# A change to a kernel

A Trainium2 kernel in Tile for eight cores. Each change is traced through the code before it is run; then its result is given, and at the end why.

## The inputs

From the reference program:

~~~python
kernel_name = 'mk_prb_d2_jaxref_r8_426ccc'
~~~

The reference program's inputs, by name, type and shape, before any split over the cores:

~~~text
L0_attn_x: bfloat16 [8, 512, 128]
L0_attn_w_qkv: bfloat16 [128, 384]
L0_attn_w_out: bfloat16 [128, 128]
L0_attn_b_out: bfloat16 [128]
L0_ffn_w_gate: bfloat16 [352, 128]
L0_ffn_w_up: bfloat16 [352, 128]
L0_ffn_w_down: bfloat16 [128, 352]
L1_attn_Wq: bfloat16 [128, 128]
L1_attn_bq: bfloat16 [128]
L1_attn_Wk: bfloat16 [128, 128]
L1_attn_bk: bfloat16 [128]
L1_attn_Wv: bfloat16 [128, 128]
L1_attn_bv: bfloat16 [128]
L1_attn_Wo: bfloat16 [128, 128]
L1_attn_bo: bfloat16 [128]
L1_ffn_Wr1: bfloat16 [128, 32]
L1_ffn_br1: bfloat16 [32]
L1_ffn_Wr2: bfloat16 [32, 8]
L1_ffn_br2: bfloat16 [8]
L1_ffn_Ws1: bfloat16 [128, 512]
L1_ffn_bs1: bfloat16 [512]
L1_ffn_Ws2: bfloat16 [512, 128]
L1_ffn_bs2: bfloat16 [128]
L1_ffn_We1: bfloat16 [8, 128, 512]
L1_ffn_be1: bfloat16 [8, 512]
L1_ffn_We2: bfloat16 [8, 512, 128]
L1_ffn_be2: bfloat16 [8, 128]
~~~

## The kernel

This version passes the check below. Parts that the changes do not touch are left out, as marked.

~~~python
from concourse import mybir
import concourse.bass as bass
BF = mybir.dt.bfloat16
FH = mybir.dt.float16
F32 = mybir.dt.float32
U16 = mybir.dt.uint16
U32 = mybir.dt.uint32
I32 = mybir.dt.int32
ALU = mybir.AluOpType
# ... lines 10 to 15 stand in the diff
        "L0_attn_x": (ALL, None, None),
        "L0_ffn_w_gate": (ALL, None),
        "L0_ffn_w_up": (ALL, None),
# ... lines 19 to 36 stand in the diff
    def engine(self, name):
        sched = self
        class E:
            def __getattr__(self, method):
                def f(*a, **k):
                    sched.record(name, method, a, k)
# ... lines 43 to 48 left out
        ps, pn = dims[0]
# ... lines 50 to 54 left out
    def count(ap):
        n = 1
        for _, c in list(ap.ap)[1:]:
            n *= c
        return n
    def cost(self, eng, method, out, ins, k):
        n = self.count(out)
        if eng == "PE":
            c = n * 0.83 if n >= 32 else 25.0
            return c / 3 if "tile_position" in k else c
        src = [i for i in ins if self.count(i) > 1] or ins
        psum = any("PSUM" in str(i.space) for i in [out] + src)
        b2 = all(self.SIZE[i.dtype] == 2 for i in [out] + src)
        if eng == "ACT":
            return (61 + n if psum else 112 + n) / 1.2 + (90 if any(not isinstance(k.get(x, 0.0), float) for x in ("bias", "scale")) else 0)
        if eng == "DVE":
            if method == "reciprocal":
                return 66 + 6.4 * n
            if method in ("tensor_reduce", "bn_stats"):
                return 66 + max(self.count(i) for i in src) / 0.96
# ... lines 75 to 90 left out
    def record(self, eng, method, a, k):
        aps = [x for x in list(a) + list(k.values()) if hasattr(x, "ap") and hasattr(x, "tensor")]
        out = k.get("out", a[0] if a else None)
        ins = [x for x in aps if x is not out]
        fn = getattr(self.engines[eng], method)
        self.add(eng, lambda: fn(*a, **k), self.cost(eng, method, out, ins, k), ins, [out])
    def add(self, eng, call, cost, ins, outs, lat=0.0, sync=()):
        rr = [self.region(x) for x in ins]
        ww = [self.region(x) for x in outs]
        prev = self.ops[-1] if self.ops else None
        if eng == "PE" and prev is not None and prev.eng == "PE" and prev.key == (ww[0][0] if ww else None) and prev.key in self.pools:
            op = prev
            op.call = (lambda f, g: (lambda: (f(), g())))(op.call, call)
            op.cost += cost
        else:
# ... lines 106 to 111 stand in the diff
        for w, regs in ((False, rr), (True, ww)):
            for name, p0, p1, lo, hi in regs:
                if name in self.avail:
                    op.start = max(op.start, self.avail[name])
                h = self.hist.setdefault(name, [])
                for o, ow, q0, q1, l2, h2 in h:
                    if o is not op and (w or ow) and q0 < p1 and p0 < q1 and l2 < hi and lo < h2:
                        op.deps.add(o)
                if w:
                    h[:] = [e for e in h if not (p0 <= e[2] and e[3] <= p1 and lo <= e[4] and e[5] <= hi)]
                h.append((op, w, p0, p1, lo, hi))
                if name in self.pools:
                    if not any(name == s for s in op.slots):
                        op.slots.append(name)
# ... lines 126 to 139 stand in the diff
        for op in reversed(ops):
            op.level = op.cost + op.lat + max((s.level + (0 if s.eng == op.eng else self.HOP) for s in op.succ), default=0.0)
        nxt = {}
        queue = {}
        for op in ops:
            for nm in op.slots:
                if first[nm] is op:
                    queue.setdefault(self.pools[nm][0], []).append(nm)
        used = {}
        free_at = {}
        ndeps = {op: len(op.deps) for op in ops}
        ready = {e: [] for e in self.engines}
        for op in ops:
            if not ndeps[op]:
                ready[op.eng].append(op)
        t_eng = dict(self.free)
        out = []
        n = 0
        def slot_time(op):
            t = 0.0
            for nm in op.slots:
                if first[nm] is op:
                    tag, bufs = self.pools[nm]
                    f = free_at.setdefault(tag, [0.0] * bufs)
# ... lines 164 to 167 left out
        while n < len(ops):
            best = None
            for e, lst in ready.items():
                cand = []
                for op in lst:
# ... lines 173 to 183 stand in the diff
            t, op = best
            ready[op.eng].remove(op)
            for nm in op.slots:
                if first[nm] is op:
                    f = free_at[self.pools[nm][0]]
# ... lines 189 to 194 stand in the diff
                    free_at[self.pools[nm][0]].append(max(o.end for o in last[nm]) + self.HOP)
            out.append(op)
# ... lines 197 to 203 stand in the diff
        for op in out:
            op.call()
        self.free = t_eng
        self.ops = []
        self.hist = {}
        self.avail = {}
        return max(t_eng.values())
def kernel(tc, ins, outs):
    nc = tc.nc
    out = outs[0]
    ET = mybir.EngineType
    with (
# ... lines 216 to 222 stand in the diff
        def S_tile(shape=(128, 3, 512), dtype=F32):
            return sd.tile(pp.tile(list(shape), dtype, name="S", tag="S", bufs=2), "S", 2)
        def M_tile(shape, dtype=F32):
            return sd.tile(pp.tile(list(shape), dtype, name="m", tag="m", bufs=2), "m", 2)
        def W_tile(shape, dtype, name, bufs=2):
            return sd.tile(wp.tile(list(shape), dtype, name=name, bufs=bufs), "w" + name, bufs)
        queues = {"sync": [nc.sync, 1900.0], "scalar": [nc.scalar, 1900.0]}
        def load(t, out, in_, q="sync"):
            queues[q][1] += 600.0
            sd.avail[t.tensor.name] = queues[q][1]
            queues[q][0].dma_start(out=out, in_=in_)
        x_sb = cp.tile([128, 4, 128], BF, name="x_sb")
        xv = ins["L0_attn_x"][0, :, :].rearrange("(p c) d -> p c d", c=4)
        load(x_sb, x_sb[:], xv)
        wsh = cp.tile([128, 176], BF, name="wsh")
# ... lines 238 to 241 left out
        wqkv = cp.tile([128, 384], BF, name="wqkv")
        load(wqkv, wqkv[:], ins["L0_attn_w_qkv"][:, :])
        w_out = cp.tile([128, 128], BF, name="w_out")
        load(w_out, w_out[:], ins["L0_attn_w_out"][:, :])
        def bcast_load(name, n):
            t = cp.tile([128, n], BF, name="bc_" + name)
            load(t, t[:], ins[name][None, :].to_broadcast([128, n]))
            return t
        b_out = bcast_load("L0_attn_b_out", 128)
        w1raw = cp.tile([128, 4, 128], BF, name="w1raw")
        for i, n in enumerate(("Wq", "Wk", "Wv", "Wo")):
            load(w1raw, w1raw[:, i, :], ins["L1_attn_" + n][:, :])
        bqv = cp.tile([128, 2], BF, name="bqv")
        load(bqv, bqv[:, 0:1], ins["L1_attn_bq"][:, None])
        load(bqv, bqv[:, 1:2], ins["L1_attn_bv"][:, None])
        wr2 = cp.tile([32, 8], BF, name="wr2")
        load(wr2, wr2[:], ins["L1_ffn_Wr2"][:, :])
        br2 = bcast_load("L1_ffn_br2", 8)
        b2 = cp.tile([10, 128], BF, name="b2")
# ... lines 261 to 263 left out
        W1r = cp.tile([128, 9, 512], BF, name="W1r")
        W1l = cp.tile([128, 9, 512], BF, name="W1l")
        wr1r = cp.tile([128, 32], BF, name="wr1r")
        wr1l = cp.tile([128, 32], BF, name="wr1l")
        W2 = cp.tile([128, 9, 4, 128], BF, name="W2")
# ... lines 269 to 271 left out
        load(wr1l, wr1l[0:127, :], ins["L1_ffn_Wr1"][127:128, :].to_broadcast([127, 32]))
        z9 = cp.tile([9, 512], BF, name="z9")
        nc.gpsimd.memset(z9[:], 0.0)
        def load_moe():
            load(W1l, W1l[127:128, :, :], z9[:])
            load(W1r, W1r[0:127, 8, :], ins["L1_ffn_Ws1"][0:127, :])
            load(W1r, W1r[127:128, 8, :], ins["L1_ffn_bs1"][None, :])
            load(W1l, W1l[0:127, 8, :], ins["L1_ffn_Ws1"][127:128, :].to_broadcast([127, 512]))
            load(W2, W2[:, 8, :, :], ins["L1_ffn_Ws2"][:, :].rearrange("(p c) d -> p c d", c=4))
            load(W1r, W1r[127:128, 0:8, :], ins["L1_ffn_be1"][None, :, :])
            load(W1l, W1l[0:127, 0:8, :],
                              ins["L1_ffn_We1"][:, 127, :][None, :, :].to_broadcast([127, 8, 512]))
            for q in range(2):
                es = slice(4 * q, 4 * q + 4)
# ... lines 286 to 292 stand in the diff
        G.memset(ident[:], 1.0)
        G.affine_select(out=ident[:], in_=ident[:], compare_op=ALU.is_equal, fill=0.0, base=0,
                        pattern=[[-1, 128]], channel_multiplier=1)
        identh = cp.tile([128, 128], FH, name="identh")
        G.tensor_copy(identh[:], ident[:])
        hm = cp.tile([128, 4], F32, name="hm")
        hm3 = cp.tile([128, 4, 4], F32, name="hm3")
        G.memset(hm3[:], 1.0)
        G.affine_select(out=hm3[:], in_=hm3[:], compare_op=ALU.is_ge, fill=0.0, base=0,
                        pattern=[[-8, 4], [-32, 4]], channel_multiplier=1)
# ... lines 303 to 308 stand in the diff
        hqs = [cp.tile([128, 432], BF, name=f"hq{i}") for i in range(2)]
        xnbs = [cp.tile([128, 4, 128], FH, name=f"xnb{L}") for L in range(2)]
        def late_consts():
            G.memset(wsend[:], 0.0)
            G.memset(vaug[0][:].rearrange("p c h w -> p (c h w)"), 1.0)
            G.memset(hqs[0][:, 352:432], 0.0)
            G.memset(hqs[1][:, 352:432], 0.0)
        def later_consts():
            G.memset(vaug[1][:].rearrange("p c h w -> p (c h w)"), 1.0)
            G.memset(xnbs[1][:, :, 127:128], 1.0)
# ... lines 319 to 324 stand in the diff
            s = W_tile([P, nb], F32, name="s" + nm)
            r = W_tile([P, nb], F32, name="r" + nm)
            vt, tt, m_and, m_max, m_add = (
                (F32, BF, 0x7F80, 0x3F80, 0x0340) if wide else (FH, FH, 0x7C00, 0x3C00, 0x2600)
            )
            v = W_tile([P, n], vt, name="v" + nm)
            t = W_tile([P, n], tt, name="t" + nm) if wide else v
            e = W_tile([P, n], tt, name="e" + nm)
            hi = v[:].bitcast(U16)
            if wide:
                hi = hi.rearrange("p (n two) -> p n two", two=2)[:, :, 1]
            def p1():
                V.tensor_reduce(out=am[:], in_=g(src), axis=AX.X, op=ALU.max, apply_absolute_value=True)
                V.tensor_scalar(out=s[:], in0=am[:], scalar1=half / 6.0, scalar2=1e-12, op0=ALU.mult, op1=ALU.max)
                V.reciprocal(r[:], s[:])
            def p2():
                V.scalar_tensor_tensor(out=g(v[:]), in0=g(src), scalar=half * (1.0 - 2.0**-13),
                                       in1=r[:].unsqueeze(2).to_broadcast([P, nb, 16]), op0=ALU.mult, op1=ALU.mult)
                V.tensor_scalar(out=e[:].bitcast(U16), in0=hi, scalar1=m_and, scalar2=None, op0=ALU.bitwise_and)
                V.tensor_scalar(out=e[:].bitcast(U16), in0=e[:].bitcast(U16), scalar1=float(m_max),
# ... lines 345 to 352 stand in the diff
        rss = [W_tile([128, 4], F32, name=f"rs{L}") for L in range(2)]
        ves = [W_tile([128, 4], F32, name=f"ve{L}") for L in range(2)]
        xTs = [cp.tile([128, 512], FH, name=f"xT{L}") for L in range(2)]
        qTs = [cp.tile([128, 4, 512], BF, name=f"qT{L}") for L in range(2)]
        qcs = [cp.tile([128, 512], BF, name=f"qc{L}") for L in range(2)]
        kTs = [cp.tile([128, 512], BF, name=f"kT{L}") for L in range(2)]
        attns = [cp.tile([128, 4, 128], BF, name=f"attn{L}") for L in range(2)]
        aTs = [cp.tile([128, 512], BF, name=f"aT{L}") for L in range(2)]
        Ering = cp.tile([128, 96, 256], BF, name="Ering")
# ... lines 362 to 364 left out
        box = {}
        def cols(hf):
            return slice(256 * hf, 256 * hf + 256)
        def chs(hf):
            return slice(2 * hf, 2 * hf + 2)
        def ln_stats(L, hf):
            src = (x_sb, x1)[L]
            for c in (2 * hf, 2 * hf + 1):
                V.bn_stats(out=sts[L][:, c, :], in_=src[:, c, :])
            for c in (2 * hf, 2 * hf + 1):
                V.bn_aggr(out=mvs[L][:, c, :], in_=sts[L][:, c, :])
            V.tensor_scalar(out=ves[L][:, chs(hf)], in0=mvs[L][:, chs(hf), 1], scalar1=1e-5, scalar2=None, op0=ALU.add)
            G.tensor_tensor(out=rss[L][:, chs(hf)], in0=ves[L][:, chs(hf)], in1=neghalf[:], op=ALU.pow)
        def ln_apply(L, hf):
            src = (x_sb, x1)[L]
            n = 128 - L
            for c in (2 * hf, 2 * hf + 1):
                V.tensor_scalar(out=xnbs[L][:, c, 0:n], in0=src[:, c, 0:n], scalar1=mvs[L][:, c, 0:1],
                                scalar2=rss[L][:, c : c + 1], op0=ALU.subtract, op1=ALU.mult)
        def xT_half(L, hf):
            ps = M_tile([128, 256], FH)
            for c in range(2):
                T.transpose(ps[:, c * 128 : (c + 1) * 128], xnbs[L][:, 2 * hf + c, :], identh[:])
            V.tensor_copy(xTs[L][:, cols(hf)], ps[:])
        def wl(L, i):
            return wqkvh[:, 128 * i : 128 * i + 128] if L == 0 else w1T[:, i, :]
        def qk_half(L, hf, act=False):
            ps = M_tile([128, 2, 256])
# ... lines 393 to 402 stand in the diff
                o = (2 * hf + c) * 128
                T.matmul(ps[:, c, :], xTs[L][:, o : o + 128], wl(L, 2), start=True, stop=True)
            V.tensor_copy(vaug[L][:, chs(hf), :, 0:8], ps[:].rearrange("p c (h w) -> p c h w", w=8))
        tiles_u = []
        slot = {}
        last_tile = {}
        for L in range(2):
            us = [(L, 0, v, 2 * kp + k2, j) for kp in range(2) for v in range(4) for j in range(4) for k2 in range(2)]
            us += [(L, 1, v, 2 * kp + k2, j) for v in range(4) for kp in range(2) for j in range(4) for k2 in range(2)]
            for t in range(22):
# ... lines 413 to 416 left out
                tiles_u.append(tu)
        NT = len(tiles_u)
        stiles = {}
        def scores(n):
# ... lines 421 to 424 left out
            for k in range(2):
                for i in range(len(us) // 2):
                    L, hf, v, kc, j = us[2 * i + k]
                    r = slice(32 * j, 32 * j + 32)
                    T.matmul(s[:, i, 256 * k : 256 * k + 256], kTs[L][r, kc * 128 : (kc + 1) * 128],
                             qTs[L][r, v, cols(hf)], start=True, stop=True, tile_position=(32 * j, 0))
        def exp(n):
            s = stiles.pop(n)
# ... lines 433 to 435 left out
            A.activation(Ering[:, o : o + m, :].rearrange("p (i k) q -> p i (k q)", k=2), s[:, 0 : m // 2, :], AF.Exp, scale=SC)
        def av(L, hf, v):
            box["av", L, hf, v] = ps = M_tile([128, 2, 4, 9])
            for c in range(2):
                for j in range(4):
                    for kc in range(4):
                        T.matmul(ps[:, c, j, :], Ering[:, slot[L, hf, v, kc, j], c * 128 : (c + 1) * 128],
                                 vaug[L][:, kc, 4 * j + v, 0:9], start=kc == 0, stop=kc == 3)
        def norm(L, hf, v):
            ps = box.pop(("av", L, hf, v))
            rd = W_tile([128, 2, 4], F32, name="rd")
            V.reciprocal(rd[:], ps[:, :, :, 8])
            V.tensor_tensor(out=attns[L][:].rearrange("p c (j v w) -> p c j v w", v=4, w=8)[:, chs(hf), :, v, :],
                            in0=ps[:, :, :, 0:8], in1=rd[:].unsqueeze(3).to_broadcast([128, 2, 4, 8]), op=ALU.mult)
        def attn_T(L, hf):
# ... lines 451 to 463 stand in the diff
        V.tensor_copy(wqkvh[:], wqkv[:])
        ln_apply(0, 0)
        xT_half(0, 0)
        wq16 = cp.tile([128, 176], FH, name="wq16")
# ... lines 468 to 473 left out
        xT_half(0, 1)
        qk_half(0, 1)
        v_half(0, 1)
        for v in range(4):
# ... lines 478 to 486 stand in the diff
        wall = cp.tile([128, 8, 152], FH, name="wall")
        q1_, q2_, q3_ = quant_ops(xn32[:], xq[:], 128, 32, 1.0, "x", True)
        def w_T():
            p1 = M_tile([128, 160], FH)
            T.transpose(p1[:, 0:128], wq16[:, 0:128], identh[:])
            T.transpose(p1[0:48, 128:160], wq16[96:128, 128:176], identh[96:128, 96:128])
# ... lines 493 to 504 stand in the diff
                T.transpose(ps[:, c * 128 : (c + 1) * 128], xq[:, c * 128 : (c + 1) * 128], identh[:])
            V.tensor_copy(xqT[:], ps[:])
        hs = [cp.tile([128, 352], F32, name=f"hs{i}") for i in range(2)]
        hquant = [quant_ops(hs[c % 2][:], hqs[c % 2][:, 0:352], 128, 22, 0.5, "h", False) for c in range(4)]
        def gu_mm(c, hf):
            ps = box["g", c, hf] = M_tile([128, 2, 176])
            for a in range(2):
                T.matmul(ps[:, a, :].rearrange("p (r n) -> p r n", r=4), xqT[:, c * 128 : (c + 1) * 128],
                         wall[:, 4 * hf : 4 * hf + 4, 44 * a : 44 * a + 44], start=True, stop=True)
        def gu_act(c, hf):
            ps = box.pop(("g", c, hf))
            th = W_tile([128, 176], F32, name="th")
            A.activation(th[:], ps[:, 0, :], AF.Tanh, scale=0.5)
            V.scalar_tensor_tensor(out=th[:], in0=th[:], scalar=1.0, in1=ps[:, 0, :], op0=ALU.add, op1=ALU.mult)
            V.tensor_tensor(out=hs[c % 2][:, hf * 176 : hf * 176 + 176], in0=th[:], in1=ps[:, 1, :], op=ALU.mult)
        pieces = (0, 176, 128, 304)
        def h_T(c):
            ps = M_tile([128, 4, 128], BF)
# ... lines 523 to 529 stand in the diff
            for i in range(4):
                o = 88 + 32 * (i // 2) + i % 2
                T.matmul(po[:].rearrange("p (r h) -> p r h", r=8), hT[:, i, :], wall[:, :, o : o + 31 : 2],
                         start=i == 0, stop=i == 3)
            V.tensor_tensor(out=xr[:, c, :], in0=po[:], in1=xb[:, c, :], op=ALU.add)
        def w1_prep():
            wl32 = W_tile([128, 3], F32, name="wl32")
            G.tensor_copy(wl32[:], w1raw[:, 0:3, 127])
            w1h = W_tile([128, 4, 128], FH, name="w1h")
            for i in range(3):
                G.tensor_scalar(out=w1h[:, i, :], in0=w1raw[:, i, :], scalar1=wl32[:, i : i + 1], scalar2=None,
                                op0=ALU.subtract)
            G.tensor_copy(w1h[:, 3, :], w1raw[:, 3, :])
            G.tensor_copy(w1h[:, 0, 127:128], bqv[:, 0:1])
            G.tensor_copy(w1h[:, 2, 127:128], bqv[:, 1:2])
            box["w1h"] = w1h
        def w1_T():
            w1h = box.pop("w1h")
            ps = M_tile([128, 4, 128], FH)
            for i in range(4):
                T.transpose(ps[:, i, :], w1h[:, i, :], identh[:])
# ... lines 551 to 553 left out
        G.tensor_tensor(out=xb[:], in0=x_sb[:], in1=b_out[:].unsqueeze(1).to_broadcast([128, 4, 128]), op=ALU.add)
# ... lines 555 to 558 left out
        for c in range(4):
            for hf in range(2):
                gu_mm(c, hf)
                gu_act(c, hf)
            for f in hquant[c]:
# ... lines 564 to 569 stand in the diff
            exp(n)
            if exps:
                sd.order(exps[-1], sd.ops[-1])
            exps.append(sd.ops[-1])
            for L in range(2):
                for hf in range(2):
                    for v in range(4):
                        if last_tile[L, hf, v] == n:
# ... lines 578 to 583 stand in the diff
            ln_apply(1, hf)
            xT_half(1, hf)
            qk_half(1, hf)
            for v in range(4):
                mask(1, hf, v)
# ... lines 589 to 594 left out
        acc = cp.tile([128, 4, 128], F32, name="acc")
        wgt = cp.tile([128, 4, 10], F32, name="wgt")
        lg = cp.tile([128, 4, 8], F32, name="lg")
        r1 = cp.tile([32, 512], F32, name="r1")
        wr1h = cp.tile([128, 32], FH, name="wr1h")
        wr2f = cp.tile([32, 8], F32, name="wr2f")
        srt = cp.tile([128, 4, 8], F32, name="srt")
        idx = cp.tile([128, 4, 8], U32, name="idx")
        ex = cp.tile([128, 4, 8], F32, name="ex")
# ... lines 604 to 609 stand in the diff
            V.tensor_tensor(out=wr1h[:], in0=wr1r[:], in1=wr1l[:], op=ALU.subtract)
            V.tensor_copy(wr2f[:], wr2[:])
            ps = M_tile([32, 512])
            T.matmul(ps[:], wr1h[:], xTs[1][:], start=True, stop=True)
            V.tensor_scalar(out=r1[:], in0=ps[:], scalar1=0.0, scalar2=None, op0=ALU.max)
        def r_2():
            pl = M_tile([128, 4, 8])
            for c in range(4):
                T.matmul(pl[:, c, :], r1[:, c * 128 : (c + 1) * 128], wr2f[:], start=True, stop=True)
            V.tensor_tensor(out=lg[:], in0=pl[:], in1=br2[:].unsqueeze(1).to_broadcast([128, 4, 8]), op=ALU.add)
            for c in range(4):
                V.max(srt[:, c, :], lg[:, c, :])
            for c in range(4):
                V.max_index(idx[:, c, :], srt[:, c, :], lg[:, c, :])
            V.tensor_tensor(out=ex[:], in0=lg[:], in1=b8(srt[:, :, 0:1]), op=ALU.subtract)
        def r_3():
            A.activation(ex[:], ex[:], AF.Exp)
            V.tensor_reduce(out=sm[:], in_=ex[:], axis=AX.X, op=ALU.add)
            V.reciprocal(sm[:], sm[:])
            V.tensor_tensor(out=ex[:], in0=ex[:], in1=b8(sm[:].unsqueeze(2)), op=ALU.mult)
            V.tensor_tensor(out=ex[:], in0=ex[:], in1=b8(sm[:].unsqueeze(2)), op=ALU.subtract)
        def r_4():
            A.activation(ex[:], ex[:], AF.Exp, scale=0.5)
            idf = W_tile([128, 4, 2], F32, name="idf")
            V.tensor_copy(idf[:], idx[:, :, 0:2])
            m1 = W_tile([128, 4, 8], F32, name="m1")
            m2 = W_tile([128, 4, 8], F32, name="m2")
            iob = io8[:].unsqueeze(1).to_broadcast([128, 4, 8])
# ... lines 638 to 643 stand in the diff
            V.memset(wgt[:, :, 8:10], 1.0)
            V.tensor_tensor(out=wgt[:, :, 0:8], in0=ex[:], in1=b8(sm[:].unsqueeze(2)), op=ALU.mult)
            box["wb"] = wb = W_tile([128, 4, 10], BF, name="wb")
            V.tensor_copy(wb[:], wgt[:])
        def r_5():
            ps = M_tile([10, 4, 128], BF)
            wb = box.pop("wb")
            for c in range(4):
                T.transpose(ps[:, c, :], wb[:, c, :], ident[:])
            V.tensor_copy(wT[:], ps[:])
        def r_6():
            po = M_tile([128, 4, 128])
# ... lines 656 to 677 stand in the diff
                T.matmul(s[:, ic // 2, (ic % 2) * 256 : (ic % 2) * 256 + 256],
                         W1h[:, e, :].rearrange("p (q c) -> p c q", c=4)[:, ic, :], xTs[1][:, cols(hf)], start=True, stop=True)
        def hid_act(hf, e):
# ... lines 681 to 714 stand in the diff
~~~

## The check

Each version is built for the chip and then run in the instruction-level simulator with its race detector on. The run must end, and the outputs must be finite and agree with the reference within bounds. A version can fail by a data race, a semaphore race, a deadlock, NaN or inf, wrong values, a read of memory that it has not written, or a refusal by the build. The simulator fills memory that was never written with NaN and refuses most reads of bytes that still belong to an earlier tile. Tile gives a tile its slot at its first write; tiles of one tag take their slots in the order in which the code first writes them, while other ready work may be reordered; a deadlock over slots is found when the kernel is built.

## Change 1, to the kernel above

~~~diff
--- before.py
+++ after.py
@@ -10,6 +10,7 @@
 AF = mybir.ActivationFunctionType
 AX = mybir.AxisListType
 SC = 1.0 / 8.0 ** 0.5
+LIMIT = 0.0
 ALL = ("core_a", "core_b", "hbm")
 def input_shard_spec():
     return {
@@ -19,18 +20,19 @@
         "L0_ffn_w_down": (ALL, None),
     }
 class _Op:
-    __slots__ = ("eng", "call", "cost", "deps", "level", "succ", "slots", "frees", "start", "end", "idx", "key", "lat")
+    __slots__ = ("eng", "call", "cost", "deps", "level", "succ", "slots", "frees", "start", "end", "idx", "key", "lat", "sync")
 class Sched:
     SIZE = {F32: 4, U32: 4, I32: 4, BF: 2, FH: 2, U16: 2}
     HOP = 170.0
     def __init__(self, nc):
         self.nc = nc
-        self.engines = {"PE": nc.tensor, "ACT": nc.scalar, "DVE": nc.vector, "POOL": nc.gpsimd}
+        self.engines = {"PE": nc.tensor, "ACT": nc.scalar, "DVE": nc.vector, "POOL": nc.gpsimd, "SP": nc.sync}
         self.pools = {}
         self.avail = {}
         self.free = dict.fromkeys(self.engines, 0.0)
         self.ops = []
         self.hist = {}
+        self.soft = set()
     def tile(self, t, tag, bufs):
         self.pools[t.tensor.name] = (tag, bufs)
         return t
@@ -106,6 +108,7 @@
             op = _Op()
             op.eng, op.call, op.cost, op.deps, op.succ = eng, call, cost, set(), []
             op.slots, op.frees, op.idx, op.lat = [], [], len(self.ops), lat
+            op.sync = sync
             op.key = ww[0][0] if ww else None
             op.start = 0.0
             self.ops.append(op)
@@ -126,14 +129,17 @@
         return op
     def order(self, a, b):
         b.deps.add(a)
+        self.soft.add((a, b))
     def flush(self):
         ops = self.ops
+        now = set(ops)
         last = {}
         first = {}
         for op in ops:
             for nm in op.slots:
                 first.setdefault(nm, op)
                 last.setdefault(nm, []).append(op)
+            op.deps.intersection_update(now)
             for d in op.deps:
                 d.succ.append(op)
         left = {nm: len(v) for nm, v in last.items()}
@@ -173,11 +179,11 @@
                     st = slot_time(op)
                     if st is None:
                         continue
-                    cand.append((max(t_eng[e], op.start, st), op))
+                    cand.append((max([t_eng[e], op.start, st] + [t_eng[x] for x in op.sync]), op))
                 if not cand:
                     continue
                 t0 = min(c[0] for c in cand)
-                c = max((c for c in cand if c[0] <= t0 + 60.0), key=lambda c: (c[1].level, -c[1].idx))
+                c = max((c for c in cand if c[0] <= t0 + 60.0), key=lambda c: (c[1].eng == "ACT" and c[1].cost < 500.0, c[1].level, -c[1].idx))
                 if best is None or c[0] < best[0]:
                     best = (c[0], c[1])
             assert best is not None, "no instruction can run"
@@ -189,6 +195,8 @@
                     f.remove(min(f))
             op.start, op.end = t, t + op.cost
             t_eng[op.eng] = op.end
+            for x in op.sync:
+                t_eng[x] = op.end
             for nm in op.slots:
                 left[nm] -= 1
                 if not left[nm]:
@@ -197,7 +205,7 @@
             n += 1
             for s in op.succ:
                 ndeps[s] -= 1
-                hop = (0.0 if op.eng == "PE" else 127.0 if op.eng == "DVE" else 116.0) if s.eng == op.eng else self.HOP
+                hop = (0.0 if op.eng == "PE" or (op, s) in self.soft else 127.0 if op.eng == "DVE" else 116.0) if s.eng == op.eng else self.HOP
                 s.start = max(s.start, op.end + op.lat + hop)
                 if not ndeps[s]:
                     ready[s.eng].append(s)
@@ -216,7 +224,7 @@
         tc.sbuf_pool(name="const", bufs=1) as cp,
         tc.sbuf_pool(name="work", bufs=2) as wp,
         tc.psum_pool(name="ps", bufs=1) as pp,
-        tc.manual_schedule(engines={ET.PE, ET.Activation, ET.DVE, ET.Pool}),
+        tc.manual_schedule(engines={ET.PE, ET.Activation, ET.DVE, ET.Pool, ET.SP}),
     ):
         sd = Sched(nc)
         V, A, G, T = (sd.engine(e) for e in ("DVE", "ACT", "POOL", "PE"))
@@ -286,7 +294,6 @@
                 load(W1r, W1r[0:127, es, :], ins["L1_ffn_We1"][es, 0:127, :].rearrange("e k i -> k e i"))
                 load(W2, W2[:, es, :, :],
                                   ins["L1_ffn_We2"][es, :, :].rearrange("e (p c) d -> p e c d", c=4))
-        load_moe()
         neghalf = cp.tile([128, 2], F32, name="neghalf")
         V.memset(neghalf[:], -0.5)
         ident = cp.tile([128, 128], BF, name="ident")
@@ -303,6 +310,16 @@
         G.affine_select(out=hm3[:], in_=hm3[:], compare_op=ALU.is_ge, fill=0.0, base=7,
                         pattern=[[8, 4], [32, 4]], channel_multiplier=-1)
         V.tensor_reduce(out=hm[:], in_=hm3[:], axis=AX.X, op=ALU.add)
+        ho = cp.tile([128, 16], F32, name="ho")
+        hob = cp.tile([128, 16], BF, name="hob")
+        G.memset(ho[:], 1.0)
+        G.affine_select(out=ho[:], in_=ho[:], compare_op=ALU.is_ge, fill=0.0, base=0, pattern=[[-8, 16]],
+                        channel_multiplier=1)
+        G.affine_select(out=ho[:], in_=ho[:], compare_op=ALU.is_ge, fill=0.0, base=7, pattern=[[8, 16]],
+                        channel_multiplier=-1)
+        G.tensor_copy(hob[:], ho[:])
+        ones = cp.tile([128, 1], BF, name="ones")
+        nc.gpsimd.memset(ones[:], 1.0)
         vaug = [cp.tile([128, 4, 16, 10], BF, name=f"vaug{L}") for L in range(2)]
         wsend = cp.tile([128, 152], FH, name="wsend")
         io8 = cp.tile([128, 8], F32, name="io8")
@@ -319,6 +336,7 @@
             for e in range(8):
                 G.memset(io8[:, e : e + 1], float(e))
         def quant_ops(src, dst, P, nb, half, nm, wide):
+            M = V if nm == "w" else G
             n = nb * 16
             g = lambda ap: ap.rearrange("p (b k) -> p b k", k=16)
             am = W_tile([P, nb], F32, name="am" + nm)
@@ -345,8 +363,8 @@
                                 scalar2=float(m_add), op0=ALU.max, op1=ALU.add)
             def p3():
                 V.tensor_tensor(out=t[:], in0=v[:], in1=e[:], op=ALU.add)
-                V.tensor_tensor(out=t[:], in0=t[:], in1=e[:], op=ALU.subtract)
-                G.tensor_tensor(out=g(dst), in0=g(t[:]), in1=s[:].unsqueeze(2).to_broadcast([P, nb, 16]), op=ALU.mult)
+                (V if wide else G).tensor_tensor(out=t[:], in0=t[:], in1=e[:], op=ALU.subtract)
+                M.tensor_tensor(out=g(dst), in0=g(t[:]), in1=s[:].unsqueeze(2).to_broadcast([P, nb, 16]), op=ALU.mult)
             return p1, p2, p3
         mvs = [W_tile([128, 4, 2], F32, name=f"mv{L}") for L in range(2)]
         sts = [W_tile([128, 4, 6], F32, name=f"st{L}") for L in range(2)]
@@ -393,10 +411,14 @@
             T.matmul(ps[:, 0, :], wl(L, 0), xTs[L][:, cols(hf)], start=True, stop=True)
             T.matmul(ps[:, 1, :], wl(L, 1), xTs[L][:, cols(hf)], start=True, stop=True)
             V.tensor_copy(qcs[L][:, cols(hf)], ps[:, 0, :])
-            (A.copy if act else V.tensor_copy)(kTs[L][:, cols(hf)], ps[:, 1, :])
+            (A.copy if act or (L and not hf) else V.tensor_copy)(kTs[L][:, cols(hf)], ps[:, 1, :])
         def mask(L, hf, v):
-            V.tensor_scalar(out=qTs[L][:, v, cols(hf)], in0=qcs[L][:, cols(hf)], scalar1=hm[:, v : v + 1],
-                                     scalar2=None, op0=ALU.mult)
+            if v >= 2 or (hf and v):
+                G.tensor_tensor(out=qTs[L][:, v, cols(hf)], in0=qcs[L][:, cols(hf)],
+                                in1=hm[:, v : v + 1].to_broadcast([128, 256]), op=ALU.mult)
+            else:
+                V.tensor_scalar(out=qTs[L][:, v, cols(hf)], in0=qcs[L][:, cols(hf)], scalar1=hm[:, v : v + 1],
+                                scalar2=None, op0=ALU.mult)
         def v_half(L, hf):
             ps = M_tile([128, 2, 128])
             for c in range(2):
@@ -451,13 +473,85 @@
             ps = M_tile([128, 256], BF)
             for c in range(2):
                 T.transpose(ps[:, c * 128 : (c + 1) * 128], attns[L][:, 2 * hf + c, :], ident[:])
-            V.tensor_copy(aTs[L][:, cols(hf)], ps[:])
+            (V.tensor_copy if L else A.copy)(aTs[L][:, cols(hf)], ps[:])
         def out_proj(L, hf, w, res, dst):
             ps = M_tile([128, 2, 128])
             for c in range(2):
                 o = (2 * hf + c) * 128
                 T.matmul(ps[:, c, :], aTs[L][:, o : o + 128], w, start=True, stop=True)
             V.tensor_tensor(out=dst[:, chs(hf), :], in0=ps[:], in1=res[:, chs(hf), :], op=ALU.add)
+        def all_gather(dst, src, lat):
+            cm = tc.collective(replica_groups=[list(range(8))], shared_outs=[dst[:]], sems=1)
+            def send():
+                cc = box["cc"] = cm.__enter__()
+                cc.remote_dma_broadcast_einops(dst[:], src, remote_sem=cc.sems[0], repeat="R p f -> S p R f")
+            def wait():
+                cc = box["cc"]
+                cc.wait_inc(cc.sems[0], 16, acquire=[dst[:]])
+                cm.__exit__(None, None, None)
+            op = sd.add("POOL", send, 100.0, [src], [dst[:]], lat=lat)
+            if "cc_end" in box:
+                sd.order(box["cc_end"], op)
+            box["cc_end"] = sd.add("POOL", wait, 100.0, [], [dst[:]])
+        safe_i = [cp.tile([1, 1], I32, name=f"safe_i{L}") for L in range(2)]
+        def check_scores(L):
+            mx = []
+            for src in (qcs[L], kTs[L]):
+                sq = W_tile([128, 512], BF, name="sq")
+                for hf in range(2):
+                    G.tensor_tensor(out=sq[:, cols(hf)], in0=src[:, cols(hf)], in1=src[:, cols(hf)], op=ALU.mult)
+                ps = M_tile([16, 512])
+                T.matmul(ps[:], hob[:], sq[:], start=True, stop=True)
+                m = W_tile([16, 1], F32, name="nmx", bufs=4)
+                V.tensor_reduce(out=m[:], in_=ps[:], axis=AX.X, op=ALU.max)
+                mx.append(m)
+            ok = W_tile([16, 1], F32, name="ok")
+            okb = W_tile([16, 1], BF, name="okb")
+            V.tensor_tensor(out=ok[:], in0=mx[0][:], in1=mx[1][:], op=ALU.mult)
+            V.tensor_scalar(out=okb[:], in0=ok[:], scalar1=(LIMIT / SC) ** 2, scalar2=None, op0=ALU.is_le)
+            ps = M_tile([1, 1])
+            T.matmul(ps[:], okb[:], ones[0:16, :], start=True, stop=True)
+            V.tensor_copy(safe_i[L][:], ps[:])
+            def load_safe():
+                box["safe", L] = nc.values_load(safe_i[L][0:1, 0:1], min_val=0, max_val=16)
+            box["safe_op", L] = sd.add("DVE", load_safe, 300.0, [safe_i[L][:]], [], sync=("PE", "ACT", "POOL"))
+        def exact_half(L, hf):
+            def f():
+                with tc.If(box["safe", L] < 16):
+                    with tc.For_i(0, 16) as h:
+                        dh = bass.ds(h, 1)
+                        qm = wp.tile([128, 256], BF, name="xqm", bufs=1)
+                        vh = wp.tile([128, 4, 10], BF, name="xvh", bufs=1)
+                        nc.vector.tensor_tensor(out=qm[:], in0=qcs[L][:, cols(hf)], in1=ho[:, dh].to_broadcast([128, 256]),
+                                                op=ALU.mult)
+                        nc.vector.tensor_copy(vh[:].unsqueeze(2), vaug[L][:, :, dh, :])
+                        bank = pp.tile([128, 512], F32, name="m", tag="m", bufs=2)
+                        for c in range(2):
+                            s = bank[:]
+                            nc.tensor.matmul(s, qm[:, c * 128 : (c + 1) * 128], kTs[L][:], start=True, stop=True)
+                            nb = wp.tile([128, 1], F32, name="xnb")
+                            nc.vector.tensor_reduce(out=nb[:], in_=s, axis=AX.X, op=ALU.max)
+                            nc.vector.tensor_scalar(out=nb[:], in0=nb[:], scalar1=-SC, scalar2=None, op0=ALU.mult)
+                            p = wp.tile([128, 512], BF, name="xp", bufs=1)
+                            nc.scalar.activation(p[:], s, AF.Exp, scale=SC, bias=nb[:, 0:1])
+                            pt = bank[:, 0:256].bitcast(BF)
+                            for k in range(4):
+                                ks = slice(k * 128, k * 128 + 128)
+                                nc.tensor.transpose(pt[:, ks], p[:, ks], ident[:])
+                            pts = wp.tile([128, 512], BF, name="xpts", bufs=1)
+                            nc.vector.tensor_copy(pts[:], pt)
+                            o = bank[:, 256:265]
+                            for k in range(4):
+                                nc.tensor.matmul(o, pts[:, k * 128 : k * 128 + 128], vh[:, k, 0:9], start=k == 0, stop=k == 3)
+                            rd = wp.tile([128, 1], F32, name="rdx")
+                            nc.vector.reciprocal(rd[:], o[:, 8:9])
+                            nc.vector.tensor_scalar(out=attns[L][:, 2 * hf + c, bass.ds(h * 8, 8)], in0=o[:, 0:8],
+                                                    scalar1=rd[:, 0:1], scalar2=None, op0=ALU.mult)
+            op = sd.add("DVE", f, 400.0, [qcs[L][:], kTs[L][:], vaug[L][:]], [attns[L][:, chs(hf), :]],
+                        sync=("PE", "ACT", "POOL"))
+            sd.order(box["safe_op", L], op)
+            sd.pools[f"x{L}{hf}"] = ("m", 2)
+            op.slots.append(f"x{L}{hf}")
         ln_stats(0, 0)
         ln_stats(0, 1)
         late_consts()
@@ -478,9 +572,13 @@
             mask(0, 1, v)
         xn32 = cp.tile([128, 512], F32, name="xn32")
         xb = cp.tile([128, 4, 128], F32, name="xb")
-        for c in range(4):
-            G.tensor_scalar(out=xn32[:, c * 128 : (c + 1) * 128], in0=x_sb[:, c, :], scalar1=mvs[0][:, c, 0:1],
-                            scalar2=rss[0][:, c : c + 1], op0=ALU.subtract, op1=ALU.mult)
+        nmr = cp.tile([128, 4], F32, name="nmr")
+        for hf in range(2):
+            V.scalar_tensor_tensor(out=nmr[:, chs(hf)], in0=mvs[0][:, chs(hf), 0], scalar=-1.0, in1=rss[0][:, chs(hf)],
+                                   op0=ALU.mult, op1=ALU.mult)
+            for c in (2 * hf, 2 * hf + 1):
+                A.activation(xn32[:, c * 128 : (c + 1) * 128], x_sb[:, c, :], AF.Identity, scale=rss[0][:, c : c + 1],
+                             bias=nmr[:, c : c + 1])
         xq = cp.tile([128, 512], FH, name="xq")
         xqT = cp.tile([128, 512], FH, name="xqT")
         xr = cp.tile([128, 4, 128], F32, name="xr")
@@ -493,12 +591,12 @@
             V.tensor_copy(wsend[:, 0:88], p1[:, 0:88])
             V.tensor_copy(wsend[:, 88:120], p1[:, 96:128])
             V.tensor_copy(wsend[0:48, 120:152], p1[0:48, 128:160])
-            def share():
-                with tc.collective(replica_groups=[list(range(8))], shared_outs=[wall[:]], sems=1) as cc:
-                    (recv,) = cc.sems
-                    cc.remote_dma_broadcast_einops(wall[:], wsend[:], remote_sem=recv, repeat="R p f -> S p R f")
-                    cc.wait_inc(recv, 16, acquire=[wall[:]])
-            sd.add("POOL", share, 2800.0, [wsend[:]], [wall[:]])
+            all_gather(wall, wsend[:], 2600.0)
+            for t in (W1l, W1r, W2):
+                first = t[0:1].rearrange("p a b -> p (a b)") if len(t.shape) == 3 else t[0:1].rearrange("p a b c -> p (a b c)")
+                G.memset(first[:, 0:1], 0.0)
+                sd.order(box["cc_end"], sd.ops[-1])
+            sd.add("SP", load_moe, 6000.0, [], [W1l[:], W1r[:], W2[:]], lat=5000.0)
         def xq_T():
             ps = M_tile([128, 512], FH)
             for c in range(4):
@@ -523,7 +621,7 @@
             for i, o in enumerate(pieces):
                 T.transpose(ps[:, i, :], hqs[c % 2][:, o : o + 128], ident[:])
             box["hT", c] = hT = W_tile([128, 4, 128], BF, name="hT")
-            V.tensor_copy(hT[:], ps[:])
+            A.copy(hT[:], ps[:])
         def o_mm(c):
             po = M_tile([128, 128])
             hT = box.pop(("hT", c))
@@ -564,6 +662,7 @@
                 f()
             h_T(c)
             o_mm(c)
+        check_scores(0)
         exps = []
         def stream(n):
             scores(n)
@@ -578,6 +677,7 @@
                             av(L, hf, v)
                             norm(L, hf, v)
         def l1_half(hf):
+            exact_half(0, hf)
             attn_T(0, hf)
             out_proj(0, hf, w_out[:], xr, x1)
             ln_stats(1, hf)
@@ -604,6 +704,10 @@
         sm = cp.tile([128, 4], F32, name="sm")
         wT = cp.tile([10, 4, 128], BF, name="wT")
         W1h = cp.tile([128, 9, 512], FH, name="W1h")
+        W2s = cp.tile([128, 8, 4, 128], BF, name="W2s")
+        wgs = cp.tile([128, 4, 8], F32, name="wgs")
+        n_i = cp.tile([1, 1], I32, name="n_i")
+        kidx = cp.tile([1, 8], U32, name="kidx")
         def b8(ap):
             return ap.to_broadcast([128, 4, 8])
         def r_1():
@@ -638,6 +742,7 @@
             V.tensor_tensor(out=m1[:], in0=iob, in1=b8(idf[:, :, 0:1]), op=ALU.is_equal)
             V.tensor_tensor(out=m2[:], in0=iob, in1=b8(idf[:, :, 1:2]), op=ALU.is_equal)
             V.tensor_tensor(out=m1[:], in0=m1[:], in1=m2[:], op=ALU.add)
+            box["sel"] = m1
             V.tensor_tensor(out=ex[:], in0=ex[:], in1=m1[:], op=ALU.mult)
             V.tensor_reduce(out=sm[:], in_=ex[:], axis=AX.X, op=ALU.add)
             V.reciprocal(sm[:], sm[:])
@@ -656,22 +761,64 @@
             for c in range(4):
                 T.matmul(po[:, c, :], wT[:, c, :], b2[:], start=True, stop=True)
             V.tensor_tensor(out=acc[:], in0=po[:], in1=x1[:], op=ALU.add)
-        def conv(e):
-            V.tensor_tensor(out=W1h[:, e, :], in0=W1r[:, e, :], in1=W1l[:, e, :], op=ALU.subtract)
+        def experts_in_use():
+            cs = W_tile([128, 8], F32, name="cs")
+            csb = W_tile([128, 8], BF, name="csb")
+            V.tensor_reduce(out=cs[:], in_=box.pop("sel")[:].rearrange("p c e -> p e c"), axis=AX.X, op=ALU.add)
+            V.tensor_copy(csb[:], cs[:])
+            ps = M_tile([1, 8])
+            T.matmul(ps[:], ones[:], csb[:], start=True, stop=True)
+            flag = W_tile([1, 8], F32, name="flag")
+            nf = W_tile([1, 1], F32, name="nf")
+            key = W_tile([1, 8], F32, name="key")
+            top = W_tile([1, 8], F32, name="top")
+            V.tensor_scalar(out=flag[:], in0=ps[:], scalar1=0.5, scalar2=None, op0=ALU.is_gt)
+            V.tensor_reduce(out=nf[:], in_=flag[:], axis=AX.X, op=ALU.add)
+            V.tensor_copy(n_i[:], nf[:])
+            V.scalar_tensor_tensor(out=key[:], in0=flag[:], scalar=16.0, in1=io8[0:1, :], op0=ALU.mult, op1=ALU.subtract)
+            V.max(top[:], key[:])
+            V.max_index(kidx[:], top[:], key[:])
+            def load_n():
+                box["n"] = nc.values_load(n_i[0:1, 0:1], engines=[ET.PE, ET.Activation, ET.DVE], min_val=0, max_val=8)
+            sd.add("DVE", load_n, 400.0, [n_i[:]], [])
+        def conv():
+            V.tensor_tensor(out=W1h[:, 8, :], in0=W1r[:, 8, :], in1=W1l[:, 8, :], op=ALU.subtract)
+        def slot_prep(i):
+            r = {}
+            def load_e():
+                e = nc.values_load(kidx[0:1, i : i + 1], engines=[ET.DVE], min_val=0, max_val=7)
+                r["e"] = bass.ds(e, 1)
+            def w1():
+                nc.vector.tensor_tensor(out=W1h[:, i, :].unsqueeze(1), in0=W1r[:, r["e"], :], in1=W1l[:, r["e"], :],
+                                        op=ALU.subtract)
+            def w2():
+                nc.vector.tensor_copy(W2s[:, i, :, :].unsqueeze(1), W2[:, r["e"], :, :])
+            def wg():
+                nc.vector.tensor_copy(wgs[:, :, i : i + 1], wgt[:, :, r["e"]])
+            ld = sd.add("DVE", load_e, 300.0, [kidx[:]], [])
+            for f, c, ins_, out_ in ((w1, 400.0, [W1r[:], W1l[:]], W1h[:, i, :]), (w2, 260.0, [W2[:]], W2s[:, i, :, :]),
+                                     (wg, 130.0, [wgt[:]], wgs[:, :, i : i + 1])):
+                sd.order(ld, sd.add("DVE", f, c, ins_, [out_]))
         for f in (r_1, r_2, r_3, r_4, r_5, r_6):
             f()
-        for e in (8, 0, 1, 2, 3, 4, 5, 6, 7):
-            conv(e)
+        check_scores(1)
+        experts_in_use()
+        conv()
+        for i in range(4):
+            slot_prep(i)
         for n in range(22, NT):
             stream(n)
             if n == last_tile[1, 0, 3]:
+                exact_half(1, 0)
                 attn_T(1, 0)
                 out_proj(1, 0, w1T[:, 3, :], acc, acc)
+                box["base", 0] = sd.ops[-1]
+        exact_half(1, 1)
         attn_T(1, 1)
         out_proj(1, 1, w1T[:, 3, :], acc, acc)
+        box["base", 1] = sd.ops[-1]
         res = [cp.tile([128, 2, 128], BF, name=f"res{hf}") for hf in range(2)]
         every = [cp.tile([128, 8, 256], BF, name=f"every{hf}") for hf in range(2)]
-        mu = [(hf, e) for hf in range(2) for e in (8, 0, 1, 2, 3, 4, 5, 6, 7)]
         def hid_mm(hf, e):
             box["s", hf, e] = s = S_tile()
             for ic in range(4):
@@ -681,34 +828,50 @@
             s = box.pop(("s", hf, e))
             box["h", hf, e] = hid = W_tile([128, 4, 256], BF, name="hid", bufs=3)
             A.activation(hid[:].rearrange("p (a b) q -> p a (b q)", b=2), s[:, 0:2, :], AF.Silu)
-        def out_mm(hf, e, last):
+        def out_mm(hf, e):
             hid = box.pop(("h", hf, e))
+            w2 = W2[:, 8, :, :] if e == 8 else W2s[:, e, :, :]
             po = M_tile([128, 2, 128])
             for c in range(2):
                 for ic in range(4):
-                    T.matmul(po[:, c, :], hid[:, ic, c * 128 : (c + 1) * 128], W2[:, e, ic, :], start=ic == 0, stop=ic == 3)
+                    T.matmul(po[:, c, :], hid[:, ic, c * 128 : (c + 1) * 128], w2[:, ic, :], start=ic == 0, stop=ic == 3)
+            sd.order(box["base", hf], sd.ops[-1])
             if e == 8:
                 V.tensor_tensor(out=acc[:, chs(hf), :], in0=po[:], in1=acc[:, chs(hf), :], op=ALU.add)
             else:
                 for c in range(2):
                     cc = 2 * hf + c
-                    dst = res[hf][:, c, :] if last else acc[:, cc, :]
-                    V.scalar_tensor_tensor(out=dst, in0=po[:, c, :], scalar=wgt[:, cc, e : e + 1], in1=acc[:, cc, :],
-                                           op0=ALU.mult, op1=ALU.add)
+                    V.scalar_tensor_tensor(out=acc[:, cc, :], in0=po[:, c, :], scalar=wgs[:, cc, e : e + 1],
+                                           in1=acc[:, cc, :], op0=ALU.mult, op1=ALU.add)
         def gather(hf):
-            with tc.collective(replica_groups=[list(range(8))], shared_outs=[every[hf][:]], sems=1) as cc:
-                (recv,) = cc.sems
-                cc.remote_dma_broadcast_einops(every[hf][:], res[hf][:].rearrange("p c d -> p (c d)"), remote_sem=recv,
-                                               repeat="R p f -> S p R f")
-                cc.wait_inc(recv, 16, acquire=[every[hf][:]])
-            nc.sync.dma_start(out=out[:, :, :].rearrange("r (p c) d -> p r c d", c=4)[:, :, chs(hf), :],
-                              in_=every[hf][:].rearrange("p r (c d) -> p r c d", c=2))
-        for t in range(len(mu)):
-            hid_mm(*mu[t])
-            sd.order(exps[-1], sd.ops[-1])
-            hid_act(*mu[t])
-            sd.order(exps[-1], sd.ops[-1])
-            out_mm(*mu[t], mu[t][1] == 7)
+            all_gather(every[hf], res[hf][:].rearrange("p c d -> p (c d)"), 3500.0)
+            sd.add("SP", lambda: nc.sync.dma_start(out=out[:, :, :].rearrange("r (p c) d -> p r c d", c=4)[:, :, chs(hf), :],
+                                                   in_=every[hf][:].rearrange("p r (c d) -> p r c d", c=2)),
+                   600.0, [every[hf][:]], [])
+        def moe(hf, es, after=None):
+            for e in es:
+                hid_mm(hf, e)
+                if after is not None:
+                    sd.order(after, sd.ops[-1])
+                hid_act(hf, e)
+                if after is not None:
+                    sd.order(after, sd.ops[-1])
+                out_mm(hf, e)
+        moe(0, (8, 0, 1), exps[-1])
+        moe(1, (8, 0, 1))
         sd.flush()
-        gather(0)
-        gather(1)
+        with tc.If(box["n"] > 2):
+            for hf in range(2):
+                moe(hf, (2, 3))
+            sd.flush()
+            with tc.If(box["n"] > 4):
+                for i in (4, 5, 6, 7):
+                    slot_prep(i)
+                for hf in range(2):
+                    moe(hf, (4, 5, 6, 7))
+                sd.flush()
+        for hf in range(2):
+            V.tensor_copy(res[hf][:], acc[:, chs(hf), :])
+        for hf in range(2):
+            gather(hf)
+        sd.flush()
~~~

### Trace

1. Hunks in order.
 - `LIMIT = 0.0`.
 - `_Op.sync`, engine "SP", `soft`, `intersection_update(now)`, a small-ACT preference, SP in the manual schedule.
 - `load_moe()` leaves the start.
 - New `ho`, `hob`, `ones`.
 - Engine swaps in `quant_ops`, `qk_half`, `mask`, `attn_T`, `h_T`.
 - New `all_gather`, `check_scores`, `exact_half` (PSUM tag "m").
 - `xn32` moves to ACT with `nmr`.
 - `wall` goes through `all_gather`, three one-element memsets follow, and `load_moe` becomes an SP op.
 - `W2s`, `wgs`, `n_i`, `kidx`, `experts_in_use`, `slot_prep`.
 - MoE under two nested `tc.If`; `res` is filled by a copy; two gathers end the kernel.

2. Scheduler. `op.call()` runs in the order of `out`, and an op enters `ready` only at `ndeps` 0. Each `sd.order(a, b)` has `a` recorded before `b`: `cc_end`, `exps[-1]`, `base`, `safe_op`, `ld`. Record order is therefore one valid order, and no dependency cycle arises. In later flushes `cc_end` and `base` come from an older flush; `intersection_update(now)` removes them before `ndeps` is counted, so no op waits for one that is gone. `sync` and `soft` change modelled times only.

3. What does `LIMIT = 0.0` do? `ok` is the product of the largest squared head norms of q and k. `scalar1=(LIMIT / SC) ** 2` is 0, so `okb` is 0 for positive norms, the 16-row matmul gives 0 and `safe_i` is 0, inside `min_val=0, max_val=16`. `box["safe", L] < 16` holds, so the exact path runs for all four halves. Its arithmetic must therefore be right.

4. Exact path, masks. The first select keeps p - 8h >= 0, the second 7 + 8h - p >= 0, so `ho[p, h]` is 1 for p in 8h..8h+7. Fast heads are 4j+v, with channels at 32j+8v = 8(4j+v). Trip h=0 takes channels 0..7, h=7 takes 56..63, h=15 takes 120..127. The writes `bass.ds(h * 8, 8)` end at 128, which fits. `vaug[L][:, :, dh, :]` is [128,4,1,10] and so is `vh[:].unsqueeze(2)`; column 8 holds the ones memset earlier.

5. Exact path, PSUM. `bank` is 512 fp32, one 2 KiB bank. For c=0: PE writes all of `s`; DVE reduces it to `nb`; ACT reads `s` with `bias=nb`, so ACT follows DVE through `nb`. The transposes need `p`, hence follow ACT, and overwrite bytes 0..1023 as 512 bf16. DVE copies to `pts`. The four matmuls to columns 256..264 need `pts`, so no PE write meets that read. DVE reads `o`; the c=1 matmul overwrites it and Tile tracks that dependency. Can the transposes spoil the accumulation through the bits? The Trainium skill's PSUM page says a first matmul clears the bank's bits and a later one adds where they are set. The group on `o` starts with `start=k == 0`, and no transpose falls inside its four matmuls. Closed.

6. Exact path, values. `exp(SC*s - SC*max)` over 512 keys, row sum from column 8, then divided: the same softmax as `av` and `norm`. Query chunk `2 * hf + c` matches `qcs[L][:, cols(hf)]` with c*128. After transposing, block k holds keys k*128.. on partitions, matching `vh[:, k, 0:9]`.

7. Slots of "m" for `bank`. `sd.pools[f"x{L}{hf}"] = ("m", 2)` with the appended slot makes the op take its turn in the queue. It is popped only when one of two entries in `free_at` exists, so the previous tile's last reader is emitted first. `xp` and `xpts` have `bufs=1`; the c=0 transposes and output matmuls precede the c=1 writes in code. One iteration's tiles do not outlive it.

8. Is the exact result placed correctly? The op lists `attns[L][:, chs(hf), :]` as output, so it follows all four `norm` writes and precedes `attn_T`. Inputs are the whole `qcs`, `kTs` and `vaug`. `load_safe` uses the default engines, and `order(safe_op, op)` puts the value before its test.

9. `load_moe` late. The memsets on element 0 of `W1l`, `W1r`, `W2` follow `cc_end`; the SP op writes all three tiles, so it follows the memsets. Element [0,0] of each is reloaded (`W1l[0:127, 0:8]`, `W1r[0:127, es]`, `W2[:, es]`), so no zero stays. `conv` and `w1` name `W1r` and `W1l` as inputs, `w2` names `W2`, and all three come later.

10. `all_gather` split. `send` enters and `wait` exits; `wait` writes `dst`, so it follows `send`. For the last two, `send(1)` is ordered after `wait(0)`, so `box["cc"]` is not overwritten early and neither semaphore overlaps. The 16 for eight peers is unchanged from the passing form. For `wall`, other Pool ops may lie between the halves, but its readers are dependants of `wait`.

11. Experts. Used experts have key 16-e (9..16), unused -e (-7..0), all distinct, so `kidx` is a permutation with used ones first. With n=8: slots 0,1, then 2,3 under n>2, then 4..7 under n>4. With n=3, slot 3 carries weight 0. `W1h[:, i]`, `W2s[:, i]` and `wgs[:, :, i]` are written for 0..3 before the first If and for 4..7 inside the second. `n` is loaded on PE, ACT and DVE, the engines used inside. `acc` collects shared and routed terms; `res` is copied after both blocks.

12. Legality. The GpSimd additions read SBUF only, among them `mask`, `sq`, `quant_ops` and memsets. The Trainium skill's PSUM page bars GpSimd from PSUM, and none touches it. DVE takes at most one PSUM input in each new op. `AF.Identity` with [128,1] scale and bias gives x*r - mean*r, equal to the old form up to rounding. `V.max` sees 8 elements. Growth is about 8 KiB for `W2s` plus a few KiB of work tiles; the full total cannot be formed here.

13. Forecast. No step found a fault. The riskiest access is the reuse of `bank` by scores, transposes and output in the always-taken exact loop, closed by the chain `nb`, `p`, `pts`, `rd`. What remains is builder behaviour for If and loops in a manual schedule, which the printed lines do not settle. Expected to pass.

Verdict before the run: it passes the check (chance of passing: 70 in 100).

### Result

The version passed the check.

## Why change 1 passed

A near version deadlocked:

~~~text
concourse.bass_interp.DeadlockException: Deadlock detected!
Tile m_1120 (needed by I-1103, BassTileConditionalBlock from kernel.py::520) is waiting for a slot of tag 'm' (without tag= or offset=, a tile's tag is its name) of pool 'ps' (bufs=2); only 1 of that tag's slots is held (by m_319), but this control-flow block can't start until as many are free as its body uses.
If the tiles on a line above must be live at the same time, raise bufs= for their tag or give some of them another tag.
Core 0, ins I-1164, InstMatmult from kernel.py::98 deadlocked waiting for instruction I-1157, InstMatmult from kernel.py::544 to start in instruction I-1164
[cut]
~~~

From that version to this one (the hunks that bear on the fault; one other is left out):

~~~diff
--- before.py
+++ after.py
@@ -526,21 +526,22 @@
                                                 op=ALU.mult)
                         nc.vector.tensor_copy(vh[:].unsqueeze(2), vaug[L][:, :, dh, :])
+                        bank = pp.tile([128, 512], F32, name="m", tag="m", bufs=2)
                         for c in range(2):
-                            s = pp.tile([128, 512], F32, name="m", tag="m", bufs=2)
-                            nc.tensor.matmul(s[:], qm[:, c * 128 : (c + 1) * 128], kTs[L][:], start=True, stop=True)
+                            s = bank[:]
+                            nc.tensor.matmul(s, qm[:, c * 128 : (c + 1) * 128], kTs[L][:], start=True, stop=True)
                             nb = wp.tile([128, 1], F32, name="xnb")
-                            nc.vector.tensor_reduce(out=nb[:], in_=s[:], axis=AX.X, op=ALU.max)
+                            nc.vector.tensor_reduce(out=nb[:], in_=s, axis=AX.X, op=ALU.max)
                             nc.vector.tensor_scalar(out=nb[:], in0=nb[:], scalar1=-SC, scalar2=None, op0=ALU.mult)
                             p = wp.tile([128, 512], BF, name="xp", bufs=1)
-                            nc.scalar.activation(p[:], s[:], AF.Exp, scale=SC, bias=nb[:, 0:1])
-                            pt = pp.tile([128, 512], BF, name="m", tag="m", bufs=2)
+                            nc.scalar.activation(p[:], s, AF.Exp, scale=SC, bias=nb[:, 0:1])
+                            pt = bank[:, 0:256].bitcast(BF)
                             for k in range(4):
                                 ks = slice(k * 128, k * 128 + 128)
                                 nc.tensor.transpose(pt[:, ks], p[:, ks], ident[:])
                             pts = wp.tile([128, 512], BF, name="xpts", bufs=1)
-                            nc.vector.tensor_copy(pts[:], pt[:])
-                            o = pp.tile([128, 9], F32, name="m", tag="m", bufs=2)
+                            nc.vector.tensor_copy(pts[:], pt)
+                            o = bank[:, 256:265]
                             for k in range(4):
-                                nc.tensor.matmul(o[:], pts[:, k * 128 : k * 128 + 128], vh[:, k, 0:9], start=k == 0, stop=k == 3)
+                                nc.tensor.matmul(o, pts[:, k * 128 : k * 128 + 128], vh[:, k, 0:9], start=k == 0, stop=k == 3)
                             rd = wp.tile([128, 1], F32, name="rdx")
                             nc.vector.reciprocal(rd[:], o[:, 8:9])
@@ -550,4 +551,6 @@
                         sync=("PE", "ACT", "POOL"))
             sd.order(box["safe_op", L], op)
+            sd.pools[f"x{L}{hf}"] = ("m", 2)
+            op.slots.append(f"x{L}{hf}")
         ln_stats(0, 0)
         ln_stats(0, 1)
~~~

The easiest place to break was PSUM tag `m`, which has two slots. `exact_half` issues a whole `tc.If` block as one scheduled op, and that block takes its own `m` tile.

Two changes, shown only together, keep it right. `bank = pp.tile([128, 512], F32, name="m", tag="m", bufs=2)` makes scores, transposes and output share one tile per head. `op.slots.append(f"x{L}{hf}")`, with `sd.pools[f"x{L}{hf}"] = ("m", 2)`, makes `Sched` give the op a turn in the `m` queue, so it is emitted only when its model has a free entry.

The near version took `s`, `pt` and `o` as separate `m` tiles and registered nothing. Its message says that `m_1120`, needed by a BassTileConditionalBlock, waits while `m_319` holds one slot, and that the block "can't start until as many are free as its body uses". A body that needs both slots cannot start beside a live `m_319`. The message gives the rule.

The message also has I-1164, a matmul issued through `Sched.record` (kernel.py::98), waiting for I-1157 at kernel.py::544, which by the hunk header is the near version's output matmul inside the block. That the work which would free `m_319` stood behind the block in an engine's order is likely, but the message does not say it. One other hunk of that diff is not printed; the message names tag `m`, which the printed lines change.

On a chip. No chip run of this version is shown, and a pass in the simulator leaves that open.

The trace in hindsight. The forecast was right. Step 7 decided it, with the slot entry and the single `bank`; it did not state the message's rule that a block waits for all the slots its body uses. Its "the previous tile's last reader is emitted first" holds only for the entry that the op takes: the other of the two may still be live.

Step 10's "its readers are dependants of `wait`" is true by `[dst[:]]`; the declared count, not a held Pool engine, makes those readers wait. `wait` itself only declares the count and stalls nothing.

Step 11 recounted: used keys 9 to 16, unused -7 to 0; right. Step 4's channels and step 5's 1024 bytes are right too.

The run settles step 13's doubt about If and loops in a manual schedule for the check. Step 12's space total was left open, and the build accepted it. Step 4 rests partly on a line left out, the call of `later_consts`, whose memset puts the ones in `vaug[1]`; the loads that step 9 names are printed.

To carry over. When a conditional block in a hand-scheduled Tile kernel takes tiles of a shared PSUM tag, count the slots its body uses, not only those it needs at once, and check that the scheduler emits it only when that many are free.
